# A change to a kernel

A Trainium2 kernel in raw Bass. Each change is traced through the code before it is run; then its result is given, and at the end why.

## The inputs

From the reference program:

~~~python
kernel_name = 'mk_recurrent_d1_jaxref_r4_a24a5a'
_drawn_inputs = setup_inputs
def setup_inputs(seed: int=0):
    np.random.seed(seed)
    _w = jnp.asarray
    def _L0_attn_setup():
        import jax, jax.numpy as jnp
        import numpy as np
        B, S, D, H = (4, 1024, 256, 16)
        DH = D // H
        key = jax.random.key(seed)
        ks = jax.random.split(key, 6)
        std = 0.02
        return {'hidden_states': jax.random.normal(ks[0], (B, S, D), jnp.float32), 'Wq': jax.random.normal(ks[1], (D, D), jnp.float32) * std, 'bq': jnp.zeros((D,), jnp.float32), 'Wqa': jax.random.normal(ks[2], (D, H), jnp.float32) * std, 'bqa': jnp.zeros((H,), jnp.float32), 'Wk': jax.random.normal(ks[3], (D, D), jnp.float32) * std, 'bk': jnp.zeros((D,), jnp.float32), 'Wka': jax.random.normal(ks[4], (D, H), jnp.float32) * std, 'bka': jnp.zeros((H,), jnp.float32), 'Wt': jax.random.normal(ks[5], (D, D), jnp.float32) * std, 'bt': jnp.zeros((D,), jnp.float32)}
    _L0_attn_in = _L0_attn_setup()
    def _L0_ffn_setup():
        import jax, jax.numpy as jnp
        import numpy as np
        B, S, H, F, E, K = (2, 256, 256, 512, 8, 2)
        key = jax.random.key(seed)
        ks = jax.random.split(key, 5)
        scale_h = 1.0 / np.sqrt(H)
        scale_f = 1.0 / np.sqrt(F)
        return {'inputs': jax.random.normal(ks[0], (B, S, H), dtype=jnp.float32), 'router_w': jax.random.normal(ks[1], (H, E), dtype=jnp.float32) * scale_h, 'w1': jax.random.normal(ks[2], (E, H, F), dtype=jnp.float32) * scale_h, 'w3': jax.random.normal(ks[3], (E, H, F), dtype=jnp.float32) * scale_h, 'w2': jax.random.normal(ks[4], (E, F, H), dtype=jnp.float32) * scale_f}
    _L0_ffn_in = _L0_ffn_setup()
    _d = {'L0_attn_hidden_states': _L0_attn_in['hidden_states'], 'L0_attn_Wq': _L0_attn_in['Wq'], 'L0_attn_bq': _L0_attn_in['bq'], 'L0_attn_Wqa': _L0_attn_in['Wqa'], 'L0_attn_bqa': _L0_attn_in['bqa'], 'L0_attn_Wk': _L0_attn_in['Wk'], 'L0_attn_bk': _L0_attn_in['bk'], 'L0_attn_Wka': _L0_attn_in['Wka'], 'L0_attn_bka': _L0_attn_in['bka'], 'L0_attn_Wt': _L0_attn_in['Wt'], 'L0_attn_bt': _L0_attn_in['bt'], 'L0_ffn_router_w': _L0_ffn_in['router_w'], 'L0_ffn_w1': _L0_ffn_in['w1'], 'L0_ffn_w3': _L0_ffn_in['w3'], 'L0_ffn_w2': _L0_ffn_in['w2']}
    _x0 = _d['L0_attn_hidden_states']
    _d['L0_attn_hidden_states'] = jax.random.normal(jax.random.fold_in(jax.random.key(seed), 1), (8, 1024, 256), dtype=_x0.dtype)
    del _x0
    return _d
def setup_inputs(seed=0):
    import zlib
    import numpy as np
    out = dict(_drawn_inputs(seed))
    spreads = {'L0_attn_bq': (0.0, 0.362),
     'L0_attn_bqa': (0.0, 0.8),
     'L0_attn_bk': (0.0, 0.8),
     'L0_attn_bka': (0.0, 0.8),
     'L0_attn_bt': (0.0, 0.357)}
    factors = {'L0_attn_Wqa': 64.0, 'L0_attn_Wk': 24.831, 'L0_attn_Wka': 8.0, 'L0_attn_Wt': 8.0}
    for name, (base, spread) in spreads.items():
        noise = np.random.default_rng([zlib.crc32(name.encode()), seed]).standard_normal(out[name].shape)
        drawn = base * np.exp(spread * noise) if base else spread * noise
        out[name] = jnp.asarray(drawn.astype(out[name].dtype))
    for name, factor in factors.items():
        out[name] = (out[name] * factor).astype(out[name].dtype)
    return out
~~~

## The kernel

This version passes the check below. Parts that the changes do not touch are left out, as marked.

~~~python
import concourse.bass as bass
from concourse import mybir
from contextlib import ExitStack
def recurrent_attention_moe(
    nc: bass.Bass,
    x_in: bass.AP,
    Wq_in: bass.AP,
    bq_in: bass.AP,
    Wqa_in: bass.AP,
    bqa_in: bass.AP,
    Wk_in: bass.AP,
    bk_in: bass.AP,
# ... lines 13 to 21 left out
):
# ... lines 23 to 31 left out
    P = 128
    B, S, D = x_in.shape
# ... lines 34 to 36 left out
    T = B * S
    NT = T // P
    KC = D // P
    FC = F // P
    BT = 4
    NB = NT // BT
    GB = 4
    NG = B // GB
    BPG = NB // NG
# ... lines 46 to 51 left out
    NR = 2 * NG
    BPR = NB // NR
    NTR = NT // NR
# ... lines 55 to 59 left out
    assert CH == FC * D and NS % 2 == 1 and E == BPG
# ... lines 61 to 67 left out
    assert TY == TPB == 2 * TQ
    SHARES = ((3, 3), (3, 3), (3, 3), (3, 3))
    SPLITS, at = [], 0
    for shares in SHARES:
        SPLITS.append([range(at, at + shares[0]), range(at + shares[0], at + sum(shares))])
        at += sum(shares)
    assert at == NCH
    x_t = x_in.rearrange("b s d -> (b s) d").rearrange("(n p) d -> p n d", p=P)
    out_t = out.rearrange("b s d -> (b s) d").rearrange("(n p) d -> p n d", p=P)
# ... lines 77 to 82 stand in the diff
    xs_t = xs_dram.rearrange("(n p) d -> p n d", p=P)
    ctx = ExitStack()
    with ctx:
        def sb(name, shape, dt):
            return ctx.enter_context(nc.sbuf_tensor(name, shape, dt))
        def sem(name):
            return ctx.enter_context(nc.semaphore(name))
        WR = sb("weights", [P, (NCH + 1) * 2 * CH], fp16)
        XX = sb("xn_both_ways", [P, 2 * BPG * BT * D], fp32)
        RA = sb("work", [P, RAW], fp32)
        AT = sb("attention_work", [P, 6 * D], fp32)
        Wq = sb("Wq", [P, KC, D], fp32)
        Wk = sb("Wk", [P, KC, D], fp32)
        WqT = sb("WqT", [P, KC, D], fp32)
# ... lines 97 to 99 left out
        before = sb("before", [P, P], bf16)
# ... lines 101 to 106 left out
        bcol = sb("bcol", [P, 2, KC], fp32)
        sbias = sb("sbias", [P, 2], fp32)
        pooled = sb("pooled", [P, 2, KC, B], fp32)
# ... lines 110 to 122 left out
        def view(region, at, shape, dt=fp32):
            n = 1
            for s in shape:
                n *= s
            size = {fp16: 2, bf16: 2}.get(dt, 4)
            v = region[:, at:at + n * size // 4]
            if dt != fp32:
                v = v.bitcast(dt)
            if len(shape) == 1:
                return v
            names = "abcd"[:len(shape)]
            kw = {c: s for c, s in zip(names[1:], shape[1:])}
            return v.rearrange("p (" + " ".join(names) + ") -> p " + " ".join(names), **kw)
        def weight_view(chunk):
            return WR[:, (chunk + 1) * 2 * CH:(chunk + 2) * 2 * CH].bitcast(fp32)
        XN = view(XX, 0, [BPG * BT, D])
        XNf = view(XX, 0, [BPG * BT * D])
        XT = view(XX, BPG * BT * D, [BPG * BT * KC * P])
        itemp = view(XX, BPG * BT * D, [NS], i32)
        XTt = view(XX, BPG * BT * D, [BPG * BT, D])
        XT4 = view(XX, BPG * BT * D, [BPG * BT, KC, P])
# ... lines 144 to 150 left out
        assert S == CH == 4 * D
# ... lines 152 to 155 left out
        IN_BLOCKS = NR - 2
        at_routing = [AT if part == IN_BLOCKS else RA[:, 2 * BW:4 * BW] for part in range(NR)]
# ... lines 158 to 163 left out
        assert 6 * NTR <= EJ and 9 * EJ + 3 * NS <= 2 * BW and 9 * EJ <= 6 * D and 2 * EJ <= 512
# ... lines 165 to 168 left out
        assert o + 2 * BW + 64 <= RAW
        GX = [[view(XX, (2 * q + s) * D, [2, KC, P], fp16) for s in range(SUB)] for q in range(2)]
        GXf = [view(XX, 2 * q * D, [SUB, 2 * D], fp16) for q in range(2)]
        XG = [view(XX, 4 * D + q * 2 * TS, [2, KC, TS], fp16) for q in range(2)]
        o = 4 * D + 4 * TS
        assert SUB == 2
        SG = view(XX, o, [FC, TS])
        HH = [view(XX, o + (1 + q) * FC * TS, [2, FC, TS], fp16) for q in range(2)]
        oy = o + 3 * FC * TS
        YB = [view(XX, oy + q * SUB * D, [SUB, D]) for q in range(2)]
        ot = oy + 2 * SUB * D
        YG = [[view(XX, (2 * q + c) * D, [D]) for c in range(2)] for q in range(TY)]
        assert 2 * TY * D <= ot
        XR = [view(XX, ot + q * D, [D]) for q in range(TQ)]
        OB = [view(XX, ot + (4 + q) * D, [D]) for q in range(TQ)]
        SF = [view(XX, ot + (8 + q) * D, [D]) for q in range(TQ)]
        XC = [view(XX, ot + (12 + q) * D, [KC, P]) for q in range(TQ)]
        of = ot + 16 * D
        assert of >= BPG * BT * D
        BE = view(XX, of, [B, D])
# ... lines 189 to 196 stand in the diff
        assert TQ * D <= 2 * BW
        PS = ctx.enter_context(nc.psum_tensor("PS", [P, 8, 512], fp32))
        psT = [PS[:, 2 * q:2 * q + 2, :].rearrange("p b (u t) -> p (b u) t", t=P) for q in range(2)]
        psTf = [PS[:, 2 * q:2 * q + 2, :].rearrange("p b n -> p (b n)") for q in range(2)]
        psS = PS[:, 4:6, :]
        psX = PS[:, 7, :]
        logits_at = 7 * 512 - (NR - 1) * NTR * E
        assert logits_at >= 6 * 512
        psL = PS[:, :, :].rearrange("p b n -> p (b n)")[:, logits_at:logits_at + NT * E].rearrange(
            "p (n e) -> p n e", e=E)
        bank = [5 if part == IN_BLOCKS else 2 for part in range(NR)]
        psRank = [PS[:, n, 0:EJ] for n in bank]
        psCnt = [PS[:, n, EJ:2 * EJ] for n in bank]
        psGU = [PS[:, f, :].rearrange("p (m t) -> p m t", m=2) for f in range(FC)]
        psXG = PS[:, 4:6, :].bitcast(fp16).rearrange("p b (c t) -> p b c t", t=TS)
        psY = PS[:, 6:8, :].rearrange("p b (s d) -> p b s d", d=D)
# ... lines 213 to 219 stand in the diff
        s_dc = sem("vector_chain")
        s_ac = sem("scalar_chain")
        s_turn = sem("pool_turn")
        s_vturn = sem("vector_turn")
        s_x = [sem(f"x_loaded{q}") for q in range(2)]
        s_var = sem("variance_ready")
        s_std = sem("std_ready")
# ... lines 227 to 249 left out
        s_pooled = sem("pooled_ready")
# ... lines 251 to 271 left out
        s_hh = sem("hidden_hi_ready")
        s_hl = sem("hidden_lo_ready")
        s_y = sem("expert_out_done")
        s_yb = sem("expert_out_copied")
        s_yst = sem("expert_out_stored")
        s_yfree = sem("expert_out_free")
        s_wtp = sem("out_weights_scaled")
        s_eff = sem("out_weights_folded")
# ... lines 280 to 286 stand in the diff
        s_xtst = sem("xnT_stored")
        s_s = sem("attention_out_done")
        s_f = sem("ffn_out_ready")
        s_sf = sem("gate_ready")
        s_o = sem("out_ready")
        s_ost = [sem(f"out_stored{q}") for q in range(TQ)]
        s_ofree = sem("out_free")
        block = ctx.enter_context(nc.Block())
        class Chain:
# ... lines 296 to 303 left out
            def leave(self, turns):
                assert self.n - self.at == self.steps, (self.n - self.at, self.steps)
                self.n, self.off = self.at + self.steps * turns, None
        @block.sync
        def _(sp):
            def load_constants():
                for dst, src in ((Wq, Wq_in), (Wk, Wk_in)):
                    sp.dma_start(dst[:, :, :], src.rearrange("(c p) n -> p c n", p=P)).then_inc(s_cl, 16)
                sp.dma_start(rw[:, :, :], router_in.rearrange("(c p) n -> p c n", p=P)).then_inc(s_cl, 16)
                for m, src in enumerate((bq_in, bk_in)):
                    for c in range(KC):
                        sp.dma_start(bcol[:, m, c:c + 1], src[c * P:(c + 1) * P].rearrange("(p a) -> p a", a=1)
                                     ).then_inc(s_cl, 16)
                sp.wait_ge(s_cm, 1)
                for dst, src in ((Wqa, Wqa_in), (Wka, Wka_in)):
                    sp.dma_start(dst[:, :, 0:H], src.rearrange("(c p) n -> p c n", p=P)).then_inc(s_cl, 16)
                for m, src in enumerate((bqa_in, bka_in)):
                    for b in range(GB):
                        sp.dma_start(sbias[HP * b:HP * b + H, m:m + 1],
                                     src.rearrange("(n a) -> n a", a=1)).then_inc(s_cl, 16)
# ... lines 324 to 346 left out
            def load_halves(i, q, first=False):
                if not first:
                    sp.wait_ge(s_sct[q], i * (2 * BT * 16))
                sp.dma_start(SC[q], rows(xs_t, i * 2 + q)).then_inc(s_scl[q], 16)
# ... lines 351 to 359 left out
            for q in range(2):
                load_halves(0, q, True)
            store_transposes(0)
            with sp.Fori(0, BPG // 2 - 2) as i:
                for q in range(2):
                    load_halves(i + 1, q)
# ... lines 366 to 370 left out
            for i in range(BPG // 2):
                for q in range(2):
                    store_block(i, 1, q, i * 2 + q + 3 < BPG)
                    if i == 0:
                        load_halves(BPG // 2 - 1, q)
                if i == BPG // 2 - 2:
                    for q in range(2):
                        load_halves(BPG // 2, q)
            store_transposes(1)
# ... lines 380 to 385 stand in the diff
                if e == E:
                    sp.wait_ge(s_zero, 16 * E)
# ... lines 388 to 401 stand in the diff
            for q in range(2):
                sp.wait_ge(s_sct[q], NB // 2 * (2 * BT * 16))
            def row_of(t):
                src = rowoff[0:1, t:t + 1] if isinstance(t, int) else rowoff[0:1, ds(t, 1)]
                return sp.value_load(src, min_val=0, max_val=E * RG - TS)
            def load_tile(t, q, first=False):
                row = row_of(t)
                if not first:
                    sp.wait_ge(s_xgt, t - 1)
                sp.dma_start(GXf[q], sorted_dram[ds(row, TS), :].rearrange("(s p) d -> p s d", p=P)
                             ).then_inc(s_g[q], 16)
            def store_tile(t, q):
                sp.wait_ge(s_yb, t + (1 + CREDIT))
                sp.dma_start(rows(y_t, t, SUB), YB[q]).then_inc(s_yst, 16)
                sp.wait_ge(s_yst, t * 16 + 16)
                sp.sem_inc(s_yfree, 1)
# ... lines 418 to 423 stand in the diff
                    store_tile(i * 2 + q, q)
            for t in range(NS - 3, NS):
                store_tile(t, t % 2)
            def load_tail(j, q):
                at = slice(j, j + 1) if isinstance(j, int) else ds(j, 1)
                sp.dma_start(XR[q], x_t[:, at, :]).then_inc(s_tx[q], 16)
                sp.dma_start(XC[q], xt_t[:, at, :].rearrange("p a (c t) -> p (a c) t", c=KC)).then_inc(s_tx[q], 16)
            def store_tail(i, q):
# ... lines 432 to 455 left out
        def _(pool):
# ... lines 457 to 501 left out
            for part in range(NR):
                pool.wait_ge(s_slots, part + 1)
                with pool.Fori(0, BPR // 2) as i:
                    for q in range(2):
                        scatter(i + part * (BPR // 2), q)
            pool.wait_ge(s_slots, NR + 1)
# ... lines 508 to 525 left out
        def _(act):
            a = nc.scalar
            ch = Chain(act, s_ac)
            def load_expert(e, q):
                for m, src in enumerate((w1_in, w3_in, w2_in)):
                    of = src[e:e + 1] if isinstance(e, int) else src[ds(e, 1)]
                    of = of.rearrange("a (c p) n -> p (a c) n", p=P)
# ... lines 533 to 535 left out
                    act.dma_start(dst.rearrange("p (c n) -> p c n", c=of.shape[1]), of).then_inc(s_w[q], 16)
            load_expert(0, 0)
            load_expert(1, 1)
            for m, dst in enumerate((WqT, WkT)):
# ... lines 540 to 549 left out
            def attention(n, split, after_probs=lambda: None):
                act.wait_ge(s_A, n + 1)
                a.copy(A.rearrange("p c n -> p (c n)"), psX[:, 0:KC * P]).then_inc(s_Ac, 1)
                for c in split[0]:
                    hi(c)
                act.wait_ge(s_mx, n + 1)
                a.activation(PR, psS.rearrange("p b n -> p (b n)"), ACT.Exp,
                             bias=small[:, 4:5], scale=SCALE, accum_out=small[:, 5:6]).then_inc(s_ex, 1)
                after_probs()
                act.wait_ge(s_pt, n + 1)
                a.copy(PT, psT[0]).then_inc(s_ptc, 1)
                for c in split[1]:
                    hi(c)
                act.wait_ge(s_pxt, n + 1)
                a.copy(pxT.rearrange("p c n -> p (c n)"), psX[:, 256:256 + KC * P]).then_inc(s_pxtc, 1)
# ... lines 565 to 576 left out
            def block_steps(i, grp, q, prefetch=False, first=False, more=True):
# ... lines 578 to 591 left out
                src = XN[:, m * BT:(m + 1) * BT, :] if isinstance(m, int) else XN[:, ds(m * BT, BT), :]
                a.activation(XS[q][:, :, 0, :], src, ACT.Copy, scale=XSC).then_inc(s_hi, 1)
# ... lines 594 to 611 left out
            def choice_weights():
                act.wait_ge(s_choice, NR)
                a.activation(imp[:, 1, :], imp[:, 1, :], ACT.Exp).then_inc(s_choice, 1)
# ... lines 615 to 619 left out
            attention(0, SPLITS[0])
            attention(1, SPLITS[1])
# ... lines 622 to 625 left out
            attention(2, SPLITS[2])
            attention(3, SPLITS[3], choice_weights)
# ... lines 628 to 632 left out
            def silu_hi(t, q):
                for h in range(2):
# ... lines 635 to 637 left out
                    a.activation(SG[:, 2 * h:2 * h + 2, :], PS[:, 2 * h:2 * h + 2, 0:TS], ACT.Silu,
# ... lines 639 to 681 left out
        def _(dve):
            v = nc.vector
            ch = Chain(dve, s_dc)
            wqa4 = Wqa[:, :, :].rearrange("p c (a h) -> p c a h", a=1).broadcast_to([P, KC, GB, HP])
            wka4 = Wka[:, :, :].rearrange("p c (a h) -> p c a h", a=1).broadcast_to([P, KC, GB, HP])
            def lo(c):
                k = 1 if c % 3 == 2 else 0
                for h in range(2):
# ... lines 690 to 693 left out
                    v.scalar_tensor_tensor(WR[:, at + CH:at + CH + CH // 2],
                                           weight_view(c)[:, h * CH // 2:(h + 1) * CH // 2], sc[:, k:k + 1],
                                           WR[:, at:at + CH // 2], ALU.mult, ALU.subtract).then_inc(s_wlo, 1)
            def attention(n, during_scores, during_sums):
                grp, k = n // 2, n % 2
                if not k:
                    v.tensor_copy(WA, wqa4).then_inc(s_wa, 1)
                else:
                    v.tensor_tensor(WA, wka4, pooled[:, 0, :, grp * GB:(grp + 1) * GB].rearrange("p c (b a) -> p c b a", a=1)
                                    .broadcast_to([P, KC, GB, HP]), ALU.mult).then_inc(s_wa, 1)
                dve.wait_ge(s_Ac, n + 1)
                ch(v.tensor_tensor(small[:, 6:7], psX[:, 500:501], sbias[:, k:k + 1], ALU.add))
                during_scores()
                dve.wait_ge(s_sc, n + 1)
                ch(v.reduce_max(small[:, 7:8], psS.rearrange("p b n -> p (b n)"), X))
                ch(v.tensor_tensor(small[:, 7:8], small[:, 7:8], small[:, 6:7], ALU.add))
                ch(v.tensor_tensor(small[:, 6:7], small[:, 6:7], small[:, 7:8], ALU.subtract))
                v.tensor_scalar(small[:, 4:5], small[:, 6:7], SCALE, None, ALU.mult).then_inc(s_mx, 1)
                dve.wait_ge(s_ex, n + 1)
                ch(v.reciprocal(small[:, 5:6], small[:, 5:6]))
                during_sums()
                dve.wait_ge(s_px, n + 1)
                v.tensor_scalar(pxn, psX[:, 0:D], small[:, 5:6], None, ALU.mult).then_inc(s_pxn, 1)
                dve.wait_ge(s_pv, n + 1)
                pv = psTf[1][:, 0:KC * P].rearrange("p (c b h) -> p c b h", c=KC, b=GB)
                own = A.rearrange("p c (b h) -> p c b h", b=GB)
                for c in range(KC):
                    mask = headmask[:, c, :].rearrange("p (a h) -> p a h", a=1).broadcast_to([P, GB, HP])
                    last = v.tensor_tensor(own[:, c], pv[:, c], mask, ALU.mult)
                ch(last)
                dst = pooled[:, k, :, grp * GB:(grp + 1) * GB]
                ch(v.tensor_reduce(dst, own, X, ALU.add))
                for c in range(KC):
                    last = v.tensor_scalar(dst[:, c, :], dst[:, c, :], bcol[:, k, c:c + 1], None, ALU.add)
                if not k:
                    last.then_inc(s_pooled, 1)
                    dve.wait_ge(s_pooled, n + 1)
                else:
                    ch(last)
                    v.tensor_tensor(dst, dst, pooled[:, 0, :, grp * GB:(grp + 1) * GB], ALU.mult).then_inc(s_pooled, 1)
# ... lines 734 to 736 left out
            def statistics(m, grp, q, nth):
# ... lines 738 to 746 left out
                v.tensor_scalar(small[:, 16 + 8 * q:16 + 8 * q + BT], meanvar[q][:, :, 1], EPS, None,
                                ALU.add).then_inc(s_var, 1)
# ... lines 749 to 752 left out
            def block_steps(i, grp, q, more=True, first=False):
# ... lines 754 to 760 left out
                ch(v.scalar_tensor_tensor(tmp, std, -0.5, std, ALU.mult, ALU.mult))
                ch(v.tensor_tensor(tmp, tmp, var, ALU.mult))
                ch(v.scalar_tensor_tensor(std, tmp, 1.5, std, ALU.add, ALU.mult))
                for u, row in enumerate(rows(m)):
                    last = v.tensor_scalar(row, row, meanvar[q][:, u, 0:1], std[:, u:u + 1],
                                           ALU.subtract, ALU.mult)
# ... lines 767 to 773 left out
                src = XN[:, m * BT:(m + 1) * BT, :] if isinstance(m, int) else XN[:, ds(m * BT, BT), :]
                v.scalar_tensor_tensor(XS[q][:, :, 1, :], src, XSC, XS[q][:, :, 0, :],
                                       ALU.mult, ALU.subtract).then_inc(s_lo, 1)
# ... lines 777 to 801 left out
            v.tensor_scalar(small_i[:, 0:2], small[:, 10:12], -1.0, 409.0, ALU.mult, ALU.add)
            ch(v.tensor_scalar(fe[:, 4:5], small[:, 10:11], -1.0, 259.0, ALU.mult, ALU.add))
# ... lines 804 to 806 left out
            v.tensor_scalar(fe[:, 2:3], fe[:, 0:1], -1.0, 254.0 - XSC_LOG, ALU.mult, ALU.add)
            v.tensor_scalar(fe[:, 3:4], fe[:, 1:2], -1.0, 254.0, ALU.mult, ALU.add)
            ch(v.tensor_scalar(fe[:, 5:6], fe[:, 4:5], -1.0, 254.0, ALU.mult, ALU.add))
            ch(v.tensor_copy(small_i[:, 0:6], fe[:, 0:6]))
            ch(v.tensor_scalar(sc[:, 0:6].bitcast(i32), small_i[:, 0:6], 23, None, ALU.logical_shift_left))
            v.tensor_tensor(sc[:, 6:7], sc[:, 2:3], sc[:, 4:5], ALU.mult)
            v.tensor_tensor(sc[:, 7:8], sc[:, 3:4], sc[:, 5:6], ALU.mult).then_inc(s_scale, 1)
            dve.wait_ge(s_scale, 1)
            def split(chunks):
                for c in chunks:
                    lo(c)
            taken = small[:, 48:56]
            n_t = small[:, 56:64]
            experts = iotaE[:, :].rearrange("p (e a) -> p e a", a=1).broadcast_to([P, E, NTR])
            resets = notfirst[:, :].rearrange("p (a j) -> p a j", a=1).broadcast_to([P, E, NTR])
            def over_e(ap):
                return ap.rearrange("p e j -> p j e")
            def each_e(ap):
                return ap.rearrange("p (a j) -> p a j", a=1).broadcast_to([P, E, NTR])
            def logits(part):
                dve.wait_ge(s_rt, BPG * (part // 2 + 1) if part != IN_BLOCKS else BPR * (part + 1))
                ch(v.tensor_copy(route[part][0][0], psL[:, part * NTR:(part + 1) * NTR, :].rearrange("p j e -> p e j")))
            def choices(part):
                (L, eq, cand, oh1, oh2, cum, cnt), rf, rc, rci, chosen = route[part]
                own = slice(part * NTR, (part + 1) * NTR)
                def choose(top, oh):
                    ch(v.reduce_max(top, over_e(L), X))
                    ch(v.tensor_tensor(eq, L, each_e(top), ALU.is_equal))
                    ch(v.scalar_tensor_tensor(cand, eq, -float(E), experts, ALU.mult, ALU.add))
                    ch(v.tensor_reduce(rc[2], over_e(cand), X, ALU.min))
                    ch(v.tensor_scalar(rc[2], rc[2], float(E), None, ALU.add))
                    ch(v.tensor_tensor(oh, experts, each_e(rc[2]), ALU.is_equal))
                choose(rc[0], oh1)
                ch(v.scalar_tensor_tensor(L, oh1, FAR, L, ALU.mult, ALU.add))
                choose(rc[1], oh2)
                v.tensor_tensor(imp[:, 1, own], rc[1], rc[0], ALU.subtract).then_inc(s_choice, 1)
                v.tensor_tensor(chosen.rearrange("p (e j) -> p e j", e=E), oh1, oh2, ALU.add).then_inc(s_rank, 1)
            def slots(part):
                (L, eq, slot, oh1, oh2, cum, cnt), rf, rc, rci, chosen = route[part]
                own = slice(part * NTR, (part + 1) * NTR)
                dve.wait_ge(s_rank, 2 * part + 2)
                v.tensor_copy(L, resets)
                ch(v.tensor_copy(cnt, psCnt[part].rearrange("p (e j) -> p e j", e=E)))
                ch(v.tensor_tensor_scan(rf[5], rf[0], rf[6], 0.0, ALU.mult, ALU.add))
                ch(v.tensor_copy(n_t, cum[:, :, NTR - 1]))
                ch(v.tensor_tensor(cum, cum, cnt, ALU.subtract))
                ch(v.tensor_tensor(slot, cum, psRank[part].rearrange("p (e j) -> p e j", e=E), ALU.add))
                if not part:
                    ch(v.tensor_scalar(taken, iotaE[:, :], float(RG), None, ALU.mult))
                ch(v.tensor_tensor(slot, slot, taken.rearrange("p (e a) -> p e a", a=1).broadcast_to([P, E, NTR]),
                                   ALU.add))
                for c, oh in enumerate((oh1, oh2)):
                    ch(v.tensor_tensor(eq, oh, slot, ALU.mult))
                    ch(v.tensor_reduce(rc[c], over_e(eq), X, ALU.add))
                    ch(v.tensor_copy(rci[c], rc[c]))
                    last = v.tensor_copy(rowidx[:, own, c], rci[c].bitcast(u32))
                last.then_inc(s_slots, 1)
                ch(v.tensor_tensor(taken, taken, n_t, ALU.add))
            def choice_weights():
                dve.wait_ge(s_choice, NR + 1)
                ch(v.tensor_scalar(imp[:, 0, :], imp[:, 1, :], 1.0, None, ALU.add))
                ch(v.reciprocal(imp[:, 0, :], imp[:, 0, :]))
                ch(v.tensor_tensor(imp[:, 1, :], imp[:, 0, :], imp[:, 1, :], ALU.mult))
            def tables():
                ends = small[:, 32:40]
                shift, steps = small[:, 16:24], small[:, 24:24 + E - 1]
                ones = small[:, 40:48]
                ch(v.scalar_tensor_tensor(n_t, iotaE[:, :], -float(RG), taken, ALU.mult, ALU.add))
                ch(v.tensor_scalar(small_i[:, 0:E], n_t, float(TS - 1), None, ALU.add))
                ch(v.tensor_scalar(small_i[:, 0:E], small_i[:, 0:E], TS.bit_length() - 1, None,
                                   ALU.logical_shift_right))
                ch(v.tensor_copy(n_t, small_i[:, 0:E]))
                ch(v.memset(ones, 1.0))
                ch(v.tensor_tensor_scan(ends, ones, n_t, 0.0, ALU.mult, ALU.add))
                ch(v.tensor_tensor(shift, ends, n_t, ALU.subtract))
                ch(v.tensor_scalar(shift, shift, float(TS), None, ALU.mult))
                ch(v.scalar_tensor_tensor(shift, iotaE[:, :], -float(RG), shift, ALU.mult, ALU.add))
                v.tensor_tensor(steps, shift[:, 1:E], shift[:, 0:E - 1], ALU.subtract)
                v.tensor_copy(zoff[:, 0:E], taken)
                v.tensor_scalar(zoff[:, E:E + 1], n_t[:, E - 1:E], float(TS), float((E - 1) * RG), ALU.mult, ALU.add)
                ch(v.tensor_scalar(tb[2], iotaT[:, :], ends[:, E - 1:E], float(TS), ALU.min, ALU.mult))
                ch(v.tensor_scalar(n_t, n_t, -float(TS), float(RG), ALU.mult, ALU.add))
                ch(v.tensor_scalar(tb[0], iotaT[:, :], ends[:, 0:1], None, ALU.is_ge))
                ch(v.scalar_tensor_tensor(tb[2], tb[0], n_t[:, 0:1], tb[2], ALU.mult, ALU.add))
                for e in range(1, E - 1):
                    ch(v.tensor_scalar(tb[1], iotaT[:, :], ends[:, e:e + 1], None, ALU.is_ge))
                    v.tensor_tensor(tb[0], tb[0], tb[1], ALU.add)
                    ch(v.scalar_tensor_tensor(tb[2], tb[1], n_t[:, e:e + 1], tb[2], ALU.mult, ALU.add))
                v.tensor_scalar(woff[:, :], tb[0], float(3 * 2 * CH), None, ALU.mult)
                v.tensor_copy(rowoff[:, :], tb[2]).then_inc(s_tables, 1)
            dve.wait_ge(s_cl, 16 * LOADS)
            dve.wait_ge(s_cm, 2)
            attention(0, lambda: (logits(0), choices(0), split(SPLITS[0][0])), lambda: (slots(0), split(SPLITS[0][1])))
            attention(1, lambda: (logits(1), choices(1), split(SPLITS[1][0])), lambda: (slots(1), split(SPLITS[1][1])))
# ... lines 901 to 912 stand in the diff
                        last = v.tensor_scalar(WTP[b % 2][:, c, :], Wt[:, c, :], pooled[:, 1, c, b:b + 1], None,
                                               ALU.mult)
# ... lines 915 to 922 stand in the diff
            ch(v.tensor_copy(past, both.bitcast(i32)))
            ch(v.tensor_scalar(of_y, past, shift[:, 0:1], None, ALU.add))
            for e in range(1, E):
                ch(v.tensor_scalar(beyond, past, float(e * RG), steps[:, e - 1:e], ALU.is_ge, ALU.mult))
                ch(v.tensor_tensor(of_y, of_y, beyond, ALU.add))
            ch(v.tensor_copy(past.bitcast(i32), of_y))
            for q in range(2):
                dve.wait_ge(s_sct[q], NB // 2 * (2 * BT * 16))
            v.tensor_copy(both, past.bitcast(u32)).then_inc(s_slots, 1)
            def hidden(t, q):
                for h in range(2):
                    dve.wait_ge(s_sg, t * 2 + (h + 1))
                    v.scalar_tensor_tensor(SG[:, 2 * h:2 * h + 2, :], PS[:, 2 * h:2 * h + 2, TS:2 * TS],
                                           sc[:, 6:7], SG[:, 2 * h:2 * h + 2, :], ALU.mult, ALU.mult
# ... lines 937 to 945 left out
            def batch(b, more=True):
                def ffn(u):
# ... lines 948 to 951 left out
                    v.scalar_tensor_tensor(FF[q], YG[u % TY][1], w, FF[q], ALU.mult, ALU.add).then_inc(s_f, 1)
                def result(u):
# ... lines 954 to 957 left out
                    bias = BE[:, b, :] if isinstance(b, int) else BE[:, ds(b, 1), :].rearrange("p a n -> p (a n)")
                    ch(v.tensor_tensor(OB[q], psAtt[q], bias, ALU.add))
                    dve.wait_ge(s_sf, j + 1)
                    ch(v.tensor_tensor(OB[q], OB[q], SF[q], ALU.mult))
                    dve.wait_ge(s_tx[q], b * (32 * TPB // TQ) + (32 * (u // TQ) + 32))
                    v.tensor_tensor(OB[q], OB[q], XR[q], ALU.add).then_inc(s_o, 1)
                if isinstance(b, int) and b == 0:
                    return ffn(0)
                for u in range(TPB):
# ... lines 967 to 972 stand in the diff
                batch(b)
            ch.leave(B - 1)
            batch(B - 1, more=False)
        @block.tensor
        def _(pe):
            t_ = nc.tensor
            pe.wait_ge(s_cl, 16 * LOADS)
            pe.wait_ge(s_cm, 2)
            for m, W in enumerate((Wq, Wk)):
                for hc in range(KC):
                    for kc in range(KC):
                        last = t_.transpose(psT[m][:, hc * KC + kc, :], W[:, kc, hc * P:(hc + 1) * P], identf[:, :])
                last.then_inc(s_wT, 1)
            pe.wait_ge(s_wTc, 2)
            def attention(n, after_scores=lambda: None):
                grp, k = n // 2, n % 2
                W, WT = ((Wq, WqT), (Wk, WkT))[k]
                WAf = WA.rearrange("p c b h -> p c (b h)")
                pe.wait_ge(s_wa, n + 1)
                for dc in range(KC):
                    for hc in range(KC):
                        t_.matmul(psX[:, dc * P:(dc + 1) * P], WT[:, hc, dc * P:(dc + 1) * P], WAf[:, hc, :],
                                  start=hc == 0, stop=hc == KC - 1)
                for hc in range(KC):
                    last = t_.matmul(psX[:, 500:501], WAf[:, hc, :], bcol[:, k, hc:hc + 1],
                                     start=hc == 0, stop=hc == KC - 1)
                last.then_inc(s_A, 1)
                pe.wait_ge(s_Ac, n + 1)
                pe.wait_ge(s_xtb, BPG * (grp + 1))
                for hf in range(2):
                    for kc in range(KC):
                        for b in range(GB):
                            n0 = b * TPB + hf * BT
                            last = t_.matmul(psS[HP * b:HP * (b + 1), hf, :], A[:, kc, HP * b:HP * (b + 1)],
                                             XT4[:, n0:n0 + BT, kc, :], start=kc == 0, stop=kc == KC - 1)
                last.then_inc(s_sc, 1)
                after_scores()
                pe.wait_ge(s_ex, n + 1)
                for j in range(TPB):
                    last = t_.transpose(psT[0][:, j, :], PR[:, j * P:(j + 1) * P], identf[:, :])
                last.then_inc(s_pt, 1)
                pe.wait_ge(s_ptc, n + 1)
                for j in range(TPB):
                    for b in range(GB):
                        last = t_.matmul(psX[HP * b:HP * (b + 1), 0:D], PT[:, j, HP * b:HP * (b + 1)],
                                         XN[:, b * TPB + j, :], start=j == 0, stop=j == TPB - 1)
                last.then_inc(s_px, 1)
                pe.wait_ge(s_pxn, n + 1)
                for kc in range(KC):
                    last = t_.transpose(psX[:, D + kc * P:D + (kc + 1) * P], pxn[:, kc * P:(kc + 1) * P],
                                        identf[:, :])
                last.then_inc(s_pxt, 1)
                pe.wait_ge(s_pxtc, n + 1)
                for hc in range(KC):
                    for kc in range(KC):
                        last = t_.matmul(psTf[1][:, hc * P:(hc + 1) * P], W[:, kc, hc * P:(hc + 1) * P],
                                         pxT[:, kc, :], start=kc == 0, stop=kc == KC - 1)
                last.then_inc(s_pv, 1)
            def transpose(n, q):
                pe.wait_ge(s_lo, n + 1)
                for u in range(BT):
                    for kc in range(KC):
                        for hl in range(2):
                            last = t_.matmul(psT[q][:, u * KC + kc, :], XS[q][:, u, hl, kc * P:(kc + 1) * P],
                                             identh[:, :], start=hl == 0, stop=hl == 1)
                last.then_inc(s_tr, 1)
            def norms(m, q, ws):
                for w in ws:
# ... lines 1041 to 1044 left out
                    for c in range(parts):
                        last = t_.matmul(psNorm[r][:, 0:width], onesb[:, :], SQ[r][:, c * width:(c + 1) * width],
                                         start=c == 0, stop=c == parts - 1)
                    last.then_inc(s_nm, 1)
            def router(n, q):
                pe.wait_ge(s_xtb, n + 1)
                for u in range(BT):
                    j = n * BT + u
                    dst = psL[:, j, :] if isinstance(j, int) else psL[:, ds(j, 1), :]
                    for kc in range(KC):
                        last = t_.matmul(dst, XTB[q][:, u, kc, :], rw[:, kc, :], start=kc == 0, stop=kc == KC - 1)
                last.then_inc(s_rt, 1)
            def ranks(part):
                chosen = route[part][4]
                pe.wait_ge(s_rank, 2 * part + 1)
                t_.matmul(psRank[part], before[:, :], chosen, start=True, stop=True)
                t_.matmul(psCnt[part], onesb[:, :], chosen, start=True, stop=True).then_inc(s_rank, 1)
            def blocks(grp):
# ... lines 1063 to 1078 left out
                if grp == NG - 1:
# ... lines 1080 to 1084 left out
            attention(0, lambda: ranks(0))
            pe.wait_ge(s_pooled, 1)
            attention(1, lambda: ranks(1))
            pe.wait_ge(s_pooled, 2)
            blocks(1)
            attention(2, lambda: ranks(NR - 1))
            pe.wait_ge(s_pooled, 3)
            attention(3)
            pe.wait_ge(s_pooled, 4)
            pe.wait_ge(s_bq, 1)
            for b in range(B):
                pe.wait_ge(s_wtp, b + 1)
                if b >= 2:
# ... lines 1098 to 1111 stand in the diff
                src = woff[0:1, t:t + 1] if isinstance(t, int) else woff[0:1, ds(t, 1)]
                return pe.value_load(src, min_val=0, max_val=WMAX)
            def transposes(t, q, nth):
                pe.wait_ge(s_g[q], nth * 16 + 16)
                for s in range(SUB):
                    for c in range(2 * KC):
                        last = t_.transpose(psXG[:, q, c, s * P:(s + 1) * P], GX[q][s][:, c // KC, c % KC, :],
                                            identh[:, :])
                last.then_inc(s_xgt, 1)
            def gate_up(t, q):
                w = offset(t)
                pe.wait_ge(s_xg, t + 1)
                for h in range(2):
                    if not (isinstance(t, int) and t == 0):
                        pe.wait_ge(s_h, t * 2 + (h - 1))
                    for f in range(2 * h, 2 * h + 2):
                        for m in range(2):
                            n = 0
                            for kc in range(KC):
                                for wl, xl in ((0, 0), (0, 1), (1, 0)):
                                    at = m * 2 * CH + wl * CH + kc * F + f * P
                                    last = t_.matmul(psGU[f][:, m, :], WR[:, ds(w + at, P)], XG[q][:, xl, kc, :],
# ... lines 1134 to 1136 left out
            def down(t, q):
# ... lines 1138 to 1140 left out
                for s in range(SUB):
                    n = 0
                    for f in range(FC):
                        for hl, wl in ((0, 0), (0, 1), (1, 0)):
                            at = 2 * 2 * CH + wl * CH + f * D
                            last = t_.matmul(psY[:, q, s, :], HH[q][:, hl, f, s * P:(s + 1) * P],
# ... lines 1147 to 1165 left out
            with pe.Fori(0, B) as b:
                for u in range(TPB):
# ... lines 1168 to 1170 left out
                    for kc in range(KC):
                        last = t_.matmul(psAtt[q], XC[q][:, kc, :], WE[:, ds(b, 1), kc, :],
# ... lines 1173 to 1177 left out
def kernel(**inputs):
# ... lines 1179 to 1184 left out
    for name in _INS:
        a = _np.ascontiguousarray(inputs[name])
        arrays[f"in_{name}_dram"] = a
        args.append(nc.dram_tensor(f"in_{name}_dram", a.shape, _mybir.dt.from_np(a.dtype), kind="ExternalInput").ap())
    shape = inputs[_INS[0]].shape
    args.append(nc.dram_tensor("out_0_dram", shape, _mybir.dt.float32, kind="ExternalOutput").ap())
# ... lines 1191 to 1193 left out
~~~

## The check

Each version is built for the chip and then run in the instruction-level simulator with its race detector on. The run must end, and the outputs must be finite and agree with the reference within bounds. A version can fail by a data race, a semaphore race, a deadlock, NaN or inf, wrong values, a read of memory that it has not written, or a refusal by the build. The simulator fills memory that was never written with NaN and refuses most reads of bytes that still belong to an earlier tile.

## Change 1, to the kernel above

~~~diff
--- before.py
+++ after.py
@@ -77,6 +77,7 @@
     xs_dram = nc.dram_tensor("xs_dram", (T, 2 * D), fp16).ap()
     sorted_dram = nc.dram_tensor("sorted_dram", (E * RG, 2 * D), fp16).ap()
     y_dram = nc.dram_tensor("y_dram", (NS * TS, D), fp32).ap()
+    be_dram = nc.dram_tensor("be_dram", (B, D), fp32).ap()
     y_t = y_dram.rearrange("(n p) d -> p n d", p=P)
     xt_dram = nc.dram_tensor("xt_dram", (T, D), fp32).ap()
     xt_t = xt_dram.rearrange("(n p) d -> p n d", p=P)
@@ -189,8 +190,9 @@
         Wt = view(XX, of + B * D, [KC, D])
         WTP = [view(XX, of + (B + 2 + 2 * q) * D, [KC, D]) for q in range(2)]
         brow = view(XX, of + (B + 6) * D, [2, D])
-        bqrep = view(XX, of + (B + 8) * D, [KC, P])
-        assert of + (B + 9) * D <= 2 * BPG * BT * D
+        bqk = view(XX, of + (B + 8) * D, [KC, B])
+        be8 = view(XX, of + (B + 9) * D, [D])
+        assert of + (B + 10) * D <= 2 * BPG * BT * D and KC * B <= D
         WE = view(RA, 0, [B, KC, D])
         assert B * KC * D <= 4 * BW
         FF = [view(RA, 4 * BW + q * D, [D]) for q in range(TQ)]
@@ -213,7 +215,7 @@
         psNorm = [PS[:, 4 + q, :] for q in range(2)]
         psAtt = [PS[:, q, 0:D] for q in range(TQ)]
         psEff = [PS[:, q, :].rearrange("p (c n) -> p c n", c=KC) for q in range(2)]
-        psBe = [PS[:, 2 + q, 0:D] for q in range(2)]
+        psBe = PS[0:B, 2, 0:D]
         s_cl = sem("constants_loaded")
         s_cm = sem("constants_made")
         s_pc = sem("pool_chain")
@@ -280,7 +282,11 @@
         s_we = sem("out_weights_ready")
         s_tc = sem("tail_column_ready")
         s_tl = sem("out_weights_loaded")
-        s_bq = sem("query_bias_spread")
+        s_bq = sem("bias_products_ready")
+        s_be = sem("bias_sums_done")
+        s_be8 = sem("biases_ready")
+        s_best = sem("biases_stored")
+        s_beld = sem("biases_spread")
         s_fa = sem("first_expert_weighted")
         s_tg = [sem(f"tail_gathered{q}") for q in range(TY)]
         s_tx = [sem(f"tail_x_loaded{q}") for q in range(TQ)]
@@ -380,6 +386,9 @@
             with sp.Fori(0, BPR // 2) as i:
                 for q in range(2):
                     load_halves(i + (BPG // 2 + 1), q)
+            for i in range(BPG // 2 + 1 + BPR // 2, NB // 2):
+                for q in range(2):
+                    load_halves(i, q)
             sp.wait_ge(s_tables, 1)
             zeros = zerosh[:, :].rearrange("p (s d) -> p s d", s=1).broadcast_to([P, SUB * 2, D])
             for e in range(E + 1):
@@ -388,14 +397,11 @@
                 row = sp.value_load(zoff[0:1, e:e + 1], min_val=0, max_val=E * RG - TS)
                 sp.dma_start(sorted_dram[ds(row, TS), :].rearrange("(p s) (c d) -> p (s c) d", p=P, d=D), zeros
                              ).then_inc(s_zero, 16)
-            for i in range(BPG // 2 + 1 + BPR // 2, NB // 2):
-                for q in range(2):
-                    load_halves(i, q)
             sp.wait_ge(s_sc, 2 * NG)
             sp.wait_ge(s_xtst, NB // 2 * 16)
             sp.dma_start(Wt, Wt_in.rearrange("(c p) n -> p c n", p=P)).then_inc(s_tl, 16)
             for m, src in enumerate((bq_in, bt_in)):
-                sp.dma_start(brow[:, m, :], src.rearrange("(a n) -> a n", a=1).broadcast_to([P, D])
+                sp.dma_start(brow[0:B, m, :], src.rearrange("(a n) -> a n", a=1).broadcast_to([B, D])
                              ).then_inc(s_tl, 16)
             sp.wait_ge(s_px, 2 * NG)
             sp.wait_ge(s_zero, 16 * (E + 1))
@@ -418,6 +424,10 @@
             load_tile(0, 0, True)
             load_tile(1, 1, True)
             load_tile(2, 0)
+            sp.wait_ge(s_be8, 1)
+            sp.dma_start(be_dram[:, :], be8[0:B, :]).then_inc(s_best, 16)
+            sp.wait_ge(s_best, 16)
+            sp.dma_start(BE, be_dram.rearrange("(a b) n -> a b n", a=1).broadcast_to([P, B, D])).then_inc(s_beld, 16)
             with sp.Fori(0, (NS - 3) // 2) as i:
                 for q in range(2):
                     load_tile(i * 2 + (3 + q), 1 - q)
@@ -901,12 +911,13 @@
             blocks(1, lambda: (logits(IN_BLOCKS), choices(IN_BLOCKS)), lambda: slots(IN_BLOCKS))
             logits(NR - 1)
             attention(2, lambda: (choices(NR - 1), split(SPLITS[2][0])),
-                      lambda: (slots(NR - 1), tables(), split(SPLITS[2][1])))
-            attention(3, lambda: split(SPLITS[3][0]), lambda: (choice_weights(), split(SPLITS[3][1])))
+                      lambda: (slots(NR - 1), split(SPLITS[2][1])))
+            attention(3, lambda: (tables(), split(SPLITS[3][0])), lambda: (choice_weights(), split(SPLITS[3][1])))
             dve.wait_ge(s_tl, 16 * 3)
-            v.tensor_copy(bqrep, bcol[:, 0, :].rearrange("p (c a) -> p c a", a=1).broadcast_to([P, KC, P])
-                          ).then_inc(s_bq, 1)
-            ch(v.tensor_tensor(brow[:, 0, :], brow[:, 0, :], brow[:, 1, :], ALU.add))
+            for c in range(KC):
+                last = v.tensor_scalar(bqk[:, c, :], pooled[:, 1, c, :], bcol[:, 0, c:c + 1], None, ALU.mult)
+            last.then_inc(s_bq, 1)
+            ch(v.tensor_tensor(brow[0:B, 0, :], brow[0:B, 0, :], brow[0:B, 1, :], ALU.add))
             for b in range(B + 1):
                 if b < B:
                     for c in range(KC):
@@ -915,8 +926,9 @@
                     last.then_inc(s_wtp, 1)
                 if b:
                     dve.wait_ge(s_eff, b)
-                    v.tensor_tensor(WE[:, b - 1], psEff[(b - 1) % 2], Wq[:, :, :], ALU.add)
-                    v.tensor_tensor(BE[:, b - 1, :], psBe[(b - 1) % 2], brow[:, 0, :], ALU.add).then_inc(s_we, 1)
+                    v.tensor_tensor(WE[:, b - 1], psEff[(b - 1) % 2], Wq[:, :, :], ALU.add).then_inc(s_we, 1)
+            dve.wait_ge(s_be, 1)
+            v.tensor_tensor(be8[0:B, :], psBe, brow[0:B, 0, :], ALU.add).then_inc(s_be8, 1)
             shift, steps = small[:, 16:24], small[:, 24:24 + E - 1]
             of_y, past, beyond = (view(AT, n * 2 * NT, [2 * NT]) for n in range(3))
             both = rowidx[:, :, :].rearrange("p j c -> p (j c)")
@@ -967,6 +979,7 @@
                     if more or u < TPB - 1:
                         ffn(u + 1)
                     result(u)
+            dve.wait_ge(s_beld, 16)
             batch(0)
             with dve.Fori(0, B - 1) as b:
                 ch.enter(b, 2 * TPB)
@@ -1098,14 +1111,15 @@
                     pe.wait_ge(s_we, b - 1)
                 for dc in range(KC):
                     for hc in range(KC):
-                        t_.matmul(psEff[b % 2][:, dc, :], WqT[:, hc, dc * P:(dc + 1) * P], WTP[b % 2][:, hc, :],
-                                  start=hc == 0, stop=hc == KC - 1)
-                for hc in range(KC):
-                    last = t_.matmul(psBe[b % 2], bqrep[:, hc, :], WTP[b % 2][:, hc, :],
-                                     start=hc == 0, stop=hc == KC - 1)
+                        last = t_.matmul(psEff[b % 2][:, dc, :], WqT[:, hc, dc * P:(dc + 1) * P], WTP[b % 2][:, hc, :],
+                                         start=hc == 0, stop=hc == KC - 1)
                 last.then_inc(s_eff, 1)
+            for hc in range(KC):
+                last = t_.matmul(psBe, bqk[:, hc, :], Wt[:, hc, :], start=hc == 0, stop=hc == KC - 1)
+            last.then_inc(s_be, 1)
             pe.wait_ge(s_tables, 1)
             pe.wait_ge(s_we, B)
+            pe.wait_ge(s_be8, 1)
             pe.wait_ge(s_wlo, 2 * NCH)
             WMAX = (E - 1) * 3 * 2 * CH
             def offset(t):
~~~

### Trace

1. Hunks in order.
   - `be_dram` (B, D) added.
   - `bqrep` replaced by `bqk` [KC, B] and `be8` [D] in XX.
   - `psBe` becomes `PS[0:B, 2, 0:D]`.
   - Semaphores s_be, s_be8, s_best, s_beld added.
   - SP: the last `load_halves` loop moves ahead of the s_tables wait and the zero stores; `brow` is loaded on B partitions only; `be8` goes to `be_dram` and returns into BE after three tile loads.
   - DVE: `tables()` moves from attention(2) sums to attention(3) scores; `bqk` is computed from `pooled` and `bcol`; BE adds leave the loop; `be8` is written once; s_beld is waited on before `batch(0)`.
   - PE: per-batch psBe matmuls become one pair after the loop, then a wait on s_be8.

2. Layout. T = 8192, NT = 64, NB = 16, NG = 2, BPG = 8, BT = 4, so XX is 64 D wide with D = 256. TS = 256 and FC = 4 give o = 8D, oy = 20D, ot = 24D, of = 40D. BE is 40D to 48D, Wt 48D to 50D, WTP 50D to 54D, brow 54D to 56D, bqk starts at 56D (16 floats), be8 is 57D to 58D. The assert reads 58D <= 64D and 16 <= 256. No views overlap each other.

3. Do the new views collide with XT (32D to 64D)? SP issues Wt only after `sp.wait_ge(s_sc, 2 * NG)` and the s_xtst wait. DVE waits for `s_tl, 16 * 3`, which descends from those. The last score matmuls and the transpose stores are therefore over before bqk or be8 is written.

4. SP order: can the moved loads starve s_tables? They wait on s_sct, so on Pool's scatters, which wait on `s_slots, part + 1`. The last increment wanted is from slots(NR - 1), in attention(2) sums, which does not need s_tables. Tables then run in attention(3) after s_Ac = 4, and nothing printed on that path waits for the zero stores. No cycle. PE's and DVE's waits on s_tables come later still.

5. Does tables() disturb attention(3)? It writes small columns 16 to 63, the tb views and zoff. Attention holds small 6:7 across during_scores, and 4, 5, 7 later. The column ranges are disjoint. `taken` is final from slots(NR - 1) through `ch`. `shift` and `steps` survive until the later remapping. The layout of small_i and tb is left out, but no attention use of them is printed.

6. psBe in bank 2. Earlier users are psT[1] and ranks. DVE reads pv in attention(3) under `ch(last)` before any s_wtp increment, and PE's new matmul follows eight s_wtp waits. psEff is in banks 0 and 1. psGU[2] reuses bank 2 only after `pe.wait_ge(s_be8, 1)`, which the DVE reader of psBe increments. Operands: K = 128, stationary 8 columns, output partitions 0 to 7, fp32, 256 columns. Legal.

7. Values: bqk[d, b] = bq[d] * pooled[d, b], multiplied by Wt, equals the old bq against pooled-scaled Wt. brow rows 0 to 7 hold bq + bt, and the addition reads only 0:B. PE reads bqk after s_bq and Wt after DVE's s_tl wait. The sums are right.

8. BE path. be8 is stored after s_be8; the read of be_dram waits for the full `s_best, 16`; DVE waits for `s_beld, 16`. The source has a zero step on its leading dim, which a DRAM source may have. SP's wait on s_be8 sits after load_tile(2, 0), whose s_xgt wait needs PE past s_be8, already met by then. No deadlock.

9. New read of `pooled` on DVE: who wrote it last, and what orders the read? For n = 3, k = 1, attention ends with
   `v.tensor_tensor(dst, dst, pooled[:, 0, ...], ALU.mult).then_inc(s_pooled, 1)`
   with dst = pooled[:, 1, :, 4:8]. It is not in `ch`. The wait `dve.wait_ge(s_pooled, n + 1)` is in the `if not k` branch only. Then comes `dve.wait_ge(s_tl, 16 * 3)`, then
   `v.tensor_scalar(bqk[:, c, :], pooled[:, 1, c, :], bcol..., ALU.mult)`,
   reading pooled[:, 1, 0, 0:8], which includes columns 4 to 7 just written.

10. Could the s_tl wait cover it? s_tl comes from SP loads issued after s_sc = 4 and s_xtst. s_sc = 4 is incremented by PE's scores, well before the final pooled product. The loads can all land before that product completes. The only printed waiter on s_pooled = 4 is PE, and nothing from PE after it reaches DVE before the bqk read.

11. Does queue order suffice? The Trainium skill's Vector engine page says the DRAIN does not make a same-engine read-after-write safe, and that a semaphore or one intervening DVE op removes the stale read. Here the two instructions are adjacent on the datapath, since a wait is handled by the sequencer. The kernel itself chains each such dependence.

12. How was the old code covered? Old first instruction was the bqrep copy from bcol, no pooled. Then `ch(v.tensor_tensor(brow...))` waited for a later DVE op to complete, and only then did the WTP products read pooled. The new bqk products stand in front of that ch, so they lose the cover. The WTP reads still have it.

13. Lines 734 to 736 are left out, between the else branch and `def statistics`. A common wait there would make the wait inside `if not k` superfluous, and `rows(m)`, used in DVE's block_steps, has no printed definition, so those lines may hold it. This cannot be proved from the page.

14. Weighing. Space, banks, the DRAM round trip and the SP reorder close. One fault stands: an unordered read-after-write on pooled[:, 1, :, 4:8] between the last product of attention(3) and the bqk products, present on every schedule. The forecast is that the race detector reports it before any output is compared.

Verdict before the run: it fails with a data race (chance of passing: 15 in 100).

### Result

The version failed with a data race.

~~~text
RaceCondition: Single-core race (core 0)
READ(pooled) without proper synchronization with prior op WRITE(pooled) which is DVE instruction #598, but this READ is only synchronized with DVE instructions through #597.
Prior Instruction I-3325 : DVE TensorTensor wait:S[vector_chain]>=273 out=[dt.float32@pooled_set+20:[[32, 128], [8, 2], [1, 4]]] in=[dt.float32@pooled_set+20:[[32, 128], [8, 2], [1, 4]], dt.float32@pooled_set+4:[[32, 128], [8, 2], [1, 4]]] op=AluOpType.mult  update:S[pooled_ready]++1
Current Instruction I-3327 : DVE TensorScalarPtr wait:S[out_weights_loaded]>=48 out=[dt.float32@xn_both_ways_set+14336:[[16384, 128], [1, 8]]] in=[dt.float32@pooled_set+16:[[32, 128], [1, 8]], dt.float32@bcol_set:[[4, 128], [1, 1]]] op0=AluOpType.mult reverse0=False op1=AluOpType.bypass reverse1=False apply_transpose=False is_tensor_scalar_addr=False is_scalar_tensor_tensor=False is_tensor_tensor_scan=False negate_second_output=False 
~~~

## Trying a fix

Step 9 found this fault: WRITE(pooled), DVE #598 (I-3325), is the last product of attention(3), and READ(pooled), I-3327, is the first bqk product, synchronized only through #597. A repair can make DVE wait for that product's s_pooled increment, the fourth, before bqk.

~~~diff
--- before.py
+++ after.py
@@ -915,4 +915,5 @@
             attention(3, lambda: (tables(), split(SPLITS[3][0])), lambda: (choice_weights(), split(SPLITS[3][1])))
             dve.wait_ge(s_tl, 16 * 3)
+            dve.wait_ge(s_pooled, 2 * NG)
             for c in range(KC):
                 last = v.tensor_scalar(bqk[:, c, :], pooled[:, 1, c, :], bcol[:, 0, c:c + 1], None, ALU.mult)
~~~

Each attention increments s_pooled once, so four calls give 2 * NG = 4, the count PE already awaits. The fourth increment belongs to the racing product and needs nothing that DVE issues later, so no deadlock arises. The bqk and WTP reads of pooled both follow the wait. A fault hidden behind the first remains possible in the moved tables() call, whose tb layout is left out, or in the BE round trip; the printed orders there close, so a pass is likely. Chance of passing: 86 in 100.

The patched version passed the check.

The run confirms that the added wait closes the reported race and that nothing hidden behind it fails the check; the patched version was not run on a chip. The patch cures the fault and keeps the whole change. It gives up only the overlap of the last `pooled` product with the first `bqk` product, which was the fault itself.

## Why change 1 failed

The deciding rule is in the Trainium skill's Vector engine page: queue order and the DRAIN do not make a same-engine read-after-write safe. The passing kernel was protected because the first instruction there read only `bcol`, and a chained `brow` add came before any read of `pooled`. On a chip, stale `bqk` values are possible when the loads have already landed, since no vector instruction stands between the two; not run.

The trace in hindsight. The forecast was right, by the reported cause. Steps 9 to 12 decided it. Two steps are false in detail. The first is step 5, "It writes small columns 16 to 63". The printed writes cover 16 to 30, 32 to 47 and 56 to 63; `taken` at 48 to 55 is only read there. The disjointness from columns 4 to 7 still holds. Its list of writes also leaves out `woff` and `rowoff`, which attention does not use in the printed lines. The second is step 4, which speaks of a DVE wait on s_tables; the printed code has such waits only on SP and PE, and DVE makes the increment, so the absence of a cycle is unaffected. Step 13 rested on left-out lines; the result settles that no wait there ordered this pair. Step 5 also left the layouts of `small_i` and `tb` open; the pass of the patched version raises nothing against them in the simulator.

To carry over. When a change puts a new reader in front of the first chained vector instruction after a helper, check that the helper's last write is waited for on the branch actually taken; a DMA wait between them counts only if that DMA depends on the write.
